# A transformer layer: masked attention followed by a gated expert feed-forward

A Trainium2 kernel in raw Bass, and a series of changes to it. Each change is traced through the code, then its result is given.

Every engine walks the same grid of batches and sixteen slots, and tables such as `PE_AT` and `DVE_AT` place the side steps in each slot, while on PE, ACT and DVE `play` also runs three main pieces per slot. On PE, `both` writes one head's scores into PSUM banks 0 to 2 (`ST + n`) and the scores for a coming head's row maxima into banks 3 to 5 (`MX + n`). ACT's `exp` turns the first into `prob`. DVE's `maxima` and `rows_max` reduce the second into `mxt`, which PE transposes, ACT scales into `negm` and SP loads into `qs`. Semaphores that count finished pieces, 48 per batch for `exp_done` and `mx_read`, order the engines.

## The inputs

The reference program's inputs, by name, type and shape:

~~~text
L0_attn_x: float32 [32, 512, 256]
L0_attn_w_qkv: float32 [768, 256]
L0_attn_b_qkv: float32 [768]
L0_attn_w_out: float32 [256, 256]
L0_attn_b_out: float32 [256]
L0_ffn_gate_W: float32 [8, 256]
L0_ffn_expert_W: float32 [8, 256, 256]
L0_ffn_out_W: float32 [256, 256]
L0_c: float32 [32, 256]
L0_wmod: float32 [256, 1536]
~~~

## The kernel

This version passes the check below. Parts that the changes do not touch are left out, as marked.

~~~python
from contextlib import ExitStack
import numpy as np
import concourse.bass as bass
from concourse import mybir
F32 = mybir.dt.float32
F16 = mybir.dt.float16
BF16 = mybir.dt.bfloat16
ALU = mybir.AluOpType
ACT = mybir.ActivationFunctionType
AX = mybir.AxisListType
P = 128
WS = 16.0
FS = 4 * WS * WS
QONE = 64.0
EPS = 1e-5
TOP_P = 0.3
SLOTS = 16
PE_AT = {
    0: [(0, "out", 0, -2), (3, "ta", 0, 1)],
    1: [(0, "out", 1, -2), (3, "mt", 1, 0)],
    2: [(0, "ta", 1, 1), (2, "pv", 3, -1)],
    3: [],
    4: [(0, "qk", 0, 1), (0, "qk", 1, 1), (1, "t2", 0, -2)],
    5: [(1, "t2", 1, -2), (1, "v", 0, 1)],
    6: [(0, "mt", 2, 0), (2, "gate", 0, -2)],
    7: [(0, "pv", 0, 0), (3, "qk", 2, 1), (3, "moe", 0, -2)],
    8: [(3, "mt", 3, 0)],
    9: [(0, "qk", 3, 1), (3, "moe", 1, -2)],
    10: [],
    11: [(0, "pv", 1, 0), (3, "moe", 2, -2)],
    12: [],
    13: [(0, "moe", 3, -2)],
    14: [(0, "v", 1, 1), (0, "mt", 0, 1)],
    15: [(0, "pv", 2, 0)],
}
BANK = {("ta", 0): 1, ("ta", 1): 0, ("mt", 1): 1, ("qk", 0): 1, ("qk", 1): 0, ("t2", 0): 1, ("t2", 1): 0,
        ("mt", 2): 0, ("v", 0): 1, ("gate", 0): 0, ("qk", 2): 0, ("moe", 0): 1, ("mt", 3): 0, ("qk", 3): 1,
        ("moe", 1): 0, ("moe", 2): 0, ("moe", 3): 1, ("mt", 0): 1, ("v", 1): 0, ("out", 0): 0, ("out", 1): 0,
        ("pv", 0): 1, ("pv", 1): 1, ("pv", 2): 0, ("pv", 3): 1}
ACT_AT = {
    0: [(2, "hf_a", 0, 1)],
    1: [(0, "hh_a", 0, 1), (2, "negm", 1, 0), (2, "hf_a", 1, 1)],
    2: [(1, "hh_a", 1, 1), (2, "ou", 3, -1)],
    4: [(0, "qk_hi", 0, 1), (0, "qk_hi", 1, 1), (1, "hf_c", 0, -2), (1, "hh_c", 0, -2), (2, "hf_c", 1, -2),
        (3, "hh_c", 1, -2)],
    5: [(2, "negm", 2, 0)],
    6: [(0, "vst", 0, 1), (1, "gate_exp", 0, -2)],
    7: [(0, "ou", 0, 0), (1, "qk_hi", 2, 1), (2, "z0", 0, -2)],
    8: [(3, "negm", 3, 0)],
    9: [(0, "qk_hi", 3, 1), (3, "oh", 0, -1), (3, "z0", 1, -2)],
    10: [(1, "oh", 1, -1)],
    11: [(2, "ou", 1, 0)],
    12: [(2, "z0", 2, -2)],
    13: [(0, "z0", 3, -2)],
    14: [(0, "vst", 1, 1), (2, "negm", 0, 1), (3, "ou", 2, 0)],
}
DVE_AT = {
    0: [(0, "rmax", 1, 0), (0, "ot", 0, -2), (3, "bn_c", 0, -2), (3, "ot", 1, -2)],
    1: [(3, "bn_c", 1, -2)],
    2: [(1, "bn_c", 2, -2), (1, "bn_c", 3, -2), (2, "ag_c", 0, -2)],
    4: [(0, "qk_lo", 0, 1), (1, "qk_lo", 1, 1), (1, "invert", 0, -1)],
    5: [(0, "rmax", 2, 0)],
    6: [(1, "gate_max", 0, -2), (3, "gate_rest", 0, -2)],
    7: [(3, "bn_a", 0, 2), (3, "bn_a", 1, 2), (3, "rmax", 3, 0)],
    8: [(0, "qk_lo", 2, 1), (0, "zs", 0, -2)],
    10: [(0, "qk_lo", 3, 1), (1, "bn_a", 2, 2), (2, "zs", 1, -2), (2, "bn_a", 3, 2)],
    11: [(0, "ag_a", 0, 2)],
    12: [(3, "zs", 2, -2)],
    13: [(1, "zs", 3, -2), (1, "rmax", 0, 1)],
}
POOL_AT = {
    0: [(0, "hl_a", 0, 2), (0, "hl_a", 1, 2), (0, "norm_c", 0, -1), (0, "xg", 0, 0), (0, "hl_c", 0, -1),
        (0, "spread", 3, 1), (0, "hl_c", 1, -1), (0, "om", 0, 0), (0, "om", 1, 0), (0, "ol", 0, 0), (0, "ol", 1, 0),
        (0, "finish", 0, -1), (0, "norm_a", 0, 3)],
    1: [(0, "finish", 1, -1), (0, "x1", 0, 0), (0, "x1", 1, 0), (0, "spread", 0, 2), (0, "spread", 1, 2)],
    6: [(0, "spread", 2, 2)],
}
SP_AT = {
    0: [(0, "store_qk", 0, 2), (0, "store_qk", 1, 2), (0, "load_a", 0, 3), (0, "load_stack", 0, 2),
        (0, "load_aug", 2, 1), (0, "load_rz", 0, 0), (0, "load_aug", 3, 1), (0, "load_stack", 1, 2),
        (0, "store_ou", 0, 1), (0, "store_qk", 3, 2), (0, "store_qk", 2, 2)],
    1: [(0, "load_stack", 2, 2), (0, "load_aug", 0, 2), (0, "store_ou", 1, 1), (0, "store_res", 0, -1),
        (0, "store_ou", 2, 1), (0, "load_gb", 0, 0), (0, "load_stack", 3, 2), (0, "load_ga", 0, 1),
        (0, "load_aug", 1, 2), (0, "store_ou", 3, 1)],
    2: [(0, "load_z", 0, 1), (0, "load_o", 0, 1)],
    3: [(0, "load_c", 0, 2), (0, "store_rz", 0, 1)],
}
PE_END = {**PE_AT, 11: [(0, "pv", 1, 0)], 12: [(3, "out", 0, -1)], 13: [(3, "out", 1, -1)], 14: [], 15: [(3, "pv", 2, 0)]}
ACT_END = {**ACT_AT, 12: [], 13: [], 14: [], 15: [(3, "ou", 2, 0)]}
DVE_END = {**DVE_AT, 12: [(3, "ot", 0, -1)], 13: [(3, "ot", 1, -1)],
           14: [(3, "bn_c", 0, -1), (3, "bn_c", 1, -1), (3, "bn_c", 2, -1), (3, "bn_c", 3, -1), (3, "ag_c", 0, -1)]}
POOL_END = {**POOL_AT, 1: [(0, "x1", 0, 0), (0, "x1", 1, 0)]}
SP_END = {0: SP_AT[0], 1: [(0, "store_ou", 1, 1), (0, "store_ou", 2, 1)]}
C_LOADS, Q_LOADS, W_LOADS, X_LOADS = 2, 3, 6, 4
SILU, SILU_T, MOD_A, WQKV, FIRST, MOD_B, WO_P, WEIGHTS, EXPERTS, GAIN, ROWS = 3, 5, 7, 13, 15, 17, 19, 27, 31, 39, 41
LATE = {("gate", 0): GAIN, ("moe", 2): ROWS}
PE_SILU_T, PE_MOD_A, PE_QKV, PE_MOD_B, PE_TURNED, PE_LATE = 1, 2, 2, 6, 7, 7
HALF = 64
PARTS = 48
MX_ROWS = 49
ST_ROWS = 50
STACK_DMAS = 4
NEG = -1e30
def build(nc, x, w_qkv, b_qkv, w_out, b_out, gate_w, expert_w, out_w, cond, wmod,
          ident_d, mask_d, kaug_d, qaug_d, sel_d, out):
    NB, S, D = x.shape
    H, HD = 16, 16
    QT = S // P
    DC = D // P
    E = gate_w.shape[0]
    HP = H // 2
    assert (S, D, QT, DC) == (512, 256, 4, 2) and E == 8
    ctx = ExitStack()
    with ctx:
        def sb(name, shape, dt):
            return ctx.enter_context(nc.sbuf_tensor(name, shape, dt))
        def sem(name):
            return ctx.enter_context(nc.semaphore(name))
        def dram(name, shape, dt):
            return nc.dram_tensor(name, shape, dt, kind="Internal").ap()
        ps = ctx.enter_context(nc.psum_tensor("ps", [P, 8, 512], F32))
        ST, MX, MISC = 0, 3, 6
        ident = sb("ident", [P, P], F32)
        mk = sb("mk", [P, 4 * P + 4 * HALF], BF16)
        wqkv_hi = sb("wqkv_hi", [P, DC, 3 * D], F16)
        wqkv_lo = sb("wqkv_lo", [P, DC, 3 * D], F16)
        wo_hi = sb("wo_hi", [P, DC, D], F16)
        wo_lo = sb("wo_lo", [P, DC, D], F16)
        moe_hi = sb("moe_hi", [P, DC, 2 * D], F16)
        moe_lo = sb("moe_lo", [P, DC, 2 * D], F16)
        gw_hi = sb("gw_hi", [P, DC, E], F16)
        gw_lo = sb("gw_lo", [P, DC, E], F16)
        bqk = sb("bqk", [P, 4], F32)
        bv = sb("bv", [P, DC], F32)
        modT = sb("modT", [P, NB, 8], F32)
        qs = sb("qs", [P, HP, S], F16)
        kz = sb("kz", [P, HP, S], F16)
        prob = sb("prob", [P, 8, 10 * P], F32)
        va = sb("va", [P, QT, H, 32], F32)
        vst = sb("vst", [P, QT, D], F32)
        mxp = sb("mxp", [P, 2, 4, 16], F32)
        mxt = sb("mxt", [P, 4, 16], F32)
        negm = sb("negm", [16, P], F16)
        xa = sb("xa", [P, QT, D], F32)
        xn_a = sb("xn_a", [P, QT, D], F32)
        st_a = sb("st_a", [P, QT, 6], F32)
        mv_a = sb("mv_a", [P, QT, 2], F32)
        ve_a = sb("ve_a", [P, QT], F32)
        nm_a = sb("nm_a", [P, QT], F32)
        rs_a = sb("rs_a", [P, QT], F32)
        hf_a = sb("hf_a", [P, DC, S], F32)
        hh_a = sb("hh_a", [P, DC, S], F16)
        hl_a = sb("hl_a", [P, DC, S], F16)
        qk_st = sb("qk_st", [P, 2, 2, S], F16)
        ou = sb("ou", [P, 4, S], F32)
        oc = sb("oc", [P, DC, S], F32)
        zc = sb("zc", [64, P], F32)
        zr = sb("zr", [64, P], F32)
        rz = sb("rz", [P, DC, S], F32)
        om = sb("om", [P, DC, S], F32)
        oh = sb("oh", [P, DC, S], F16)
        ol = sb("ol", [P, DC, S], F16)
        xc = sb("xc", [P, QT, D], F32)
        xg = sb("xg", [P, QT, D], F32)
        ga_bc = sb("ga_bc", [P, 2, D], F32)
        gb_bc = sb("gb_bc", [P, D], F32)
        ot = sb("ot", [P, QT, D], F32)
        x1 = sb("x1", [P, QT, D], F32)
        x1_last, x1_pre = xn_a, xa
        sel = rz[0:HALF].rearrange("p c t -> p (c t)")
        ga_last, gb_last = vst[:, 0:2, :], vst[:, 2, :]
        zg_l = om[:].rearrange("p c (u d) -> p (c u) d", u=2)
        xn_c = sb("xn_c", [P, QT, D], F32)
        st_c = sb("st_c", [P, QT, 6], F32)
        mv_c = sb("mv_c", [P, QT, 2], F32)
        ve_c = sb("ve_c", [P, QT], F32)
        nm_c = sb("nm_c", [P, QT], F32)
        rs_c = sb("rs_c", [P, QT], F32)
        hf_c = sb("hf_c", [P, DC, S], F32)
        res_l = hf_c[:].rearrange("p c (u d) -> p (c u) d", u=2)
        hh_c = sb("hh_c", [P, DC, S], F16)
        hl_c = sb("hl_c", [P, DC, S], F16)
        gmax = sb("gmax", [P, QT], F32)
        gsub = sb("gsub", [P, QT, E], F32)
        gexp = sb("gexp", [P, QT, E], F32)
        gsum = sb("gsum", [P, QT], F32)
        grec = sb("grec", [P, QT], F32)
        gp = sb("gp", [P, QT, E], F32)
        gtop = sb("gtop", [P, QT, E], F32)
        gcnt = sb("gcnt", [P, QT], F32)
        gcnt0 = sb("gcnt0", [P, QT], F32)
        scl = sb("scl", [P, 2, QT], F32)
        z0 = sb("z0", [P, QT, D], F32)
        zs = sb("zs", [P, QT, D], F32)
        zg = sb("zg", [P, QT, D], F32)
        res = sb("res", [P, QT, D], F32)
        neg_half = sb("neg_half", [P, QT], F32)
        spare = prob[:].rearrange("p a b -> p (a b)")
        taken = [0]
        def lend(rows, *dims):
            size = int(np.prod(dims))
            got = spare[0:rows, taken[0]:taken[0] + size]
            taken[0] += size
            if len(dims) == 2:
                got = got.rearrange("p (a b) -> p a b", a=dims[0])
            if len(dims) == 3:
                got = got.rearrange("p (a b c) -> p a b c", a=dims[0], b=dims[1])
            return got
        def rows_of(buf, rows, first, *dims):
            got = buf[:].rearrange("p a b -> p (a b)")[0:rows, first:first + int(np.prod(dims))]
            if len(dims) == 2:
                got = got.rearrange("p (a b) -> p a b", a=dims[0])
            if len(dims) == 3:
                got = got.rearrange("p (a b c) -> p a b c", a=dims[0], b=dims[1])
            return got
        wq_nat, wo_nat, ow_nat = lend(P, 6, D), lend(P, DC, D), lend(P, DC, D)
        g_nat, c_nat, wm_nat, b_raw = lend(E, D), lend(NB, D), lend(P, DC, 5 * D), lend(P, 4)
        c_exp, c_silu = lend(NB, D), lend(NB, D)
        ex_nat = rows_of(zg, P, 0, 2, DC, D)
        wg_nat = rows_of(x1, P, 0, DC, 2, D)
        mrow = rows_of(res, NB, 0, 3 * D)
        c_silu_t, bv_rep = rows_of(xn_c, P, 0, DC, NB), rows_of(xn_c, P, 64, DC, NB)
        bo_bc, g_sgn = rows_of(xn_c, NB, 128, D), rows_of(xn_c, NB, 384, 2 * D)
        g_abs = rows_of(hf_c, NB, 0, 2 * D)
        wo_p = oc[:, 0, :].rearrange("p (k d) -> p k d", k=DC)
        wo_f = zs[:, 2:4, :]
        m_nat = om[:].rearrange("p a b -> p (a b)")[:, 0:4 * P + 4 * HALF]
        ow_t = zs[:, 0:2, :]
        qk_d = dram("qk_d", [2, 2, P, 3, S], F16)
        ou_d = dram("ou_d", [4 * P, S], F32)
        rz_d = dram("rz_d", [H, S], F32)
        rows_d = dram("rows_d", [NB, 3 * D], F32)
        block = ctx.enter_context(nc.Block())
        s = {}
        def sm(name):
            if name not in s:
                s[name] = sem(name)
            return s[name]
        for name in ("ld_c", "ld_m", "ld_q", "ld_w", "ld_x", "set_dve", "set_pe", "set_act", "set_ready", "rows_stored", "kaug_loaded",
                     "xa_loaded", "lna_stats", "lna_aggr", "lna_ready", "rsa_ready", "xna_ready",
                     "ta_ready", "hfa_ready", "hha_ready", "hla_ready", "qk_ready", "qk_hi", "qk_lo",
                     "qk_stored0", "qk_stored1", "qk_stored2", "qk_stored3", "stack_loaded0", "stack_loaded1",
                     "stack_loaded2", "stack_loaded3", "mxt_ready",
                     "v_ready", "v_evicted", "va_ready", "mx_ready", "mx_read", "mt_ready", "nm_ready",
                     "aug_loaded", "st_ready", "exp_done", "pv_done", "ou_ready", "ou_stored",
                     "zc_loaded", "oc_loaded", "zr_ready", "rz_stored", "rz_loaded", "om_ready", "oh_ready",
                     "ol_ready", "out_ready", "ot_ready", "x1_ready", "xc_loaded", "ga_loaded", "xg_ready",
                     "lnc_stats", "lnc_aggr", "lnc_ready", "rsc_ready", "xnc_ready", "gb_loaded",
                     "t2_ready", "hfc_ready", "hhc_ready", "hlc_ready", "gate_ready", "gate_step", "gate_exp",
                     "scl_ready", "sel_loaded", "zb_ready", "zg_last", "res_last", "last_rows", "moe_ready", "z0_ready", "zs_ready", "zg_ready", "res_ready", "res_stored"):
            sm(name)
        def wait(eng, name, value):
            if value > 0:
                eng.wait_ge(s[name], value)
        READ = {"ta": ("hha_ready", 2), "qk": ("qk_lo", 4), "mt": ("nm_ready", 4), "t2": ("hhc_ready", 2),
                "gate": ("gate_step", 8), "moe": ("zs_ready", 4), "v": ("v_evicted", 2), "out": ("ot_ready", 2),
                "pv": ("ou_ready", 4)}
        LAST = NB - 1
        PRE = NB - 2
        TAIL = {("out", 0, PRE): (3, "mx_read", NB * 48), ("out", 1, PRE): (4, "mx_read", NB * 48),
                ("moe", 2, PRE - 1): (5, "mx_read", NB * 48), ("moe", 3, PRE - 1): (2, "exp_done", NB * 48),
                ("t2", 0, PRE): (3, "ot_ready", PRE * 2 + 1), ("t2", 1, PRE): (4, "ot_ready", PRE * 2 + 2),
                ("gate", 0, PRE): (5, "zs_ready", PRE * 4 - 1), ("out", 0, LAST): (6, "ou_ready", LAST * 4 + 3),
                ("out", 1, LAST): (7, "ou_ready", LAST * 4 + 4), ("moe", 0, PRE): (2, "zs_ready", PRE * 4),
                ("moe", 1, PRE): (0, "om_ready", NB * 2), ("moe", 2, PRE): (1, "om_ready", NB * 2),
                ("moe", 3, PRE): (3, "hhc_ready", PRE * 2 + 1), ("t2", 0, LAST): (6, "ot_ready", LAST * 2 + 1),
                ("t2", 1, LAST): (7, "ot_ready", LAST * 2 + 2), ("gate", 0, LAST): (4, "hhc_ready", PRE * 2 + 2),
                ("moe", 0, LAST): (5, "gate_step", PRE * 8 + 2), ("moe", 1, LAST): (6, "hlc_ready", NB * 2),
                ("moe", 2, LAST): (7, "hlc_ready", NB * 2), ("moe", 3, LAST): (2, "zs_ready", PRE * 4 + 1)}
        def bank_of(name, n, b):
            return TAIL[name, n, b][0] if (name, n, b) in TAIL else MISC + BANK[name, n]
        def live(b):
            return 0 <= b < NB
        def iterations(eng, one, drain=None, end=0):
            for i in range(-2, NB + end if drain else NB + 2):
                one(i)
            if drain:
                drain()
        early = ("load_a", "bn_a", "ag_a", "norm_a")
        def play(i, t, table, steps, part=None, late={}):
            for place in range(4):
                for at, name, n, off in table.get(t, []):
                    if at == place and live(i + off) and not (name in early and i + off == 0):
                        steps[name](i + off, n)
                    elif at == place and i + off == -2 and (name, n) in late:
                        late[name, n]()
                if part is not None and place < 3:
                    part(i, t, place)
        SIDE = [(t, name, n, off) for t in range(SLOTS) for at, name, n, off in sorted(PE_AT.get(t, []), key=lambda x: x[0])]
# ... lines 290 to 300 left out
        def max_at(i, t):
            return (i + 1, t - 8) if t >= 8 else (i, t + 8)
        CHUNK = [[(0, 0, 1), (1, 1, 1), (2, 2, 1), (3, 3, 1)], [(0, 1, 3), (2, 3, 1)], [(1, 2, 2)]]
        PCOL = {0: 4 * P, 1: 8 * P, 2: 7 * P}
        BLOCKS = [4, 4, 2]
        MX_AT = [(0, 5), (11, 1), (7, 1)]
        MOVES = [6, 2, 2]
        ROWS_AT = [[(0, 0, 1, 0), (1, 1, 1, 1), (2, 2, 1, 2), (3, 3, 1, 3)], [(3, 0, 3, 1), (2, 1, 1, 0)],
                   [(1, 0, 1, 0), (2, 0, 1, 1)]]
        def mask_key(u):
            return mk[:, u * P:(u + 1) * P]
        EYE = mk[:, 4 * P:4 * P + 4 * HALF]
        @block.sync
        def _(sp):
            def ld(name, dst, src, **kw):
                sp.dma_start(dst, src, **kw).then_inc(s[name], 16)
# ... lines 317 to 339 left out
            def load_a(b, _):
                wait(sp, "xna_ready", b * QT)
                sp.dma_start(xa[:], x[b].rearrange("(t p) d -> p t d", p=P)).then_inc(s["xa_loaded"], 16)
# ... lines 343 to 362 left out
            def load_aug(b, g):
                wait(sp, "nm_ready", b * 4 + g + 1)
                sp.dma_start(qs[MX_ROWS::HALF, 2 * g:2 * g + 2, :].rearrange("j a (t q) -> j (a t) q", t=QT),
                             negm[:]).then_inc(s["aug_loaded"], 16)
            def last_rows():
                wait(sp, "va_ready", NB * 4)
                src = rows_d[LAST:NB, 0:2 * D].rearrange("o (k d) -> o k d", k=2).broadcast_to([P, 2, D])
                sp.dma_start(ga_last, src).then_inc(s["last_rows"], 16)
                sp.dma_start(gb_last, rows_d[LAST:NB, 2 * D:3 * D].broadcast_to([P, D])).then_inc(s["last_rows"], 16)
# ... lines 372 to 419 left out
            def load_c(b, _):
                wait(sp, "xg_ready", b)
                sp.dma_start(xc[:], x[b].rearrange("(t p) d -> p t d", p=P)).then_inc(s["xc_loaded"], 16)
# ... lines 423 to 430 left out
            def load_gb(b, _):
                wait(sp, "zg_ready", b * 2)
                wait(sp, "rows_stored", 16)
                sp.dma_start(gb_bc[:], rows_d[b:b + 1, 2 * D:3 * D].broadcast_to([P, D])).then_inc(
                    s["gb_loaded"], 16)
            def store_res(b, _):
                wait(sp, "res_ready", (b + 1) * 2)
                sp.dma_start(out[b].rearrange("(t p) d -> p t d", p=P), res[:]).then_inc(s["res_stored"], 16)
# ... lines 439 to 452 left out
            def one(i):
                for t in range(SLOTS):
                    play(i, t, SP_END if i == PRE else SP_AT, steps)
# ... lines 456 to 458 left out
        def _(pe):
            mm = nc.tensor.matmul
            def turn(n, src, rows=P):
                return nc.tensor.transpose(ps[:, n // 4, (n % 4) * P:(n % 4) * P + rows], src, ident[0:rows, 0:rows])
# ... lines 463 to 483 left out
            def modulation_b():
                pe.wait_ge(s["ld_w"], W_LOADS * 16)
                modulation(3, 2, (4, 3))
# ... lines 487 to 495 left out
            def products(dst, pairs):
                for n, (a, b) in enumerate(pairs):
                    x_ = mm(dst, a, b, start=(n == 0), stop=(n == len(pairs) - 1))
                return x_
# ... lines 500 to 513 left out
            def halves_c(b):
                return (hh_a, hl_a) if b == LAST else (hh_c, hl_c)
            def spread_z(b):
                wait(pe, "zr_ready", b + 1)
                wait(pe, "sel_loaded", 16)
                wait(pe, "exp_done", NB * 48)
                for c in range(DC):
                    for u in range(QT):
# ... lines 522 to 547 left out
            def ta(b, n):
                dst = to("ta", n, b)
                wait(pe, "xna_ready", (b + 1) * QT)
                for t in range(QT):
                    x_ = nc.tensor.transpose(dst[:, t * P:(t + 1) * P], xn_a[:, t, n * P:(n + 1) * P], ident[:])
                x_.then_inc(s["ta_ready"], 1)
            def t2(b, n):
# ... lines 555 to 584 left out
            def mt(b, n):
                dst = to("mt", n, b)
                wait(pe, "mxt_ready", b * 4 + n + 1)
                nc.tensor.transpose(dst[0:16, 0:P], mxt[:, n, :], ident[:]).then_inc(s["mt_ready"], 1)
# ... lines 589 to 604 left out
                    t = slice(u * P, (u + 1) * P)
                    pairs = []
                    for c in range(DC):
                        pairs += [(hh_c[:, c, t], gw_hi[:, c, :]), (hh_c[:, c, t], gw_lo[:, c, :]),
                                  (hl_c[:, c, t], gw_hi[:, c, :])]
                    x_ = products(dst[:, u * E:(u + 1) * E], pairs)
                x_.then_inc(s["gate_ready"], 1)
            def moe(b, n):
                if (b, n) == (0, 0):
                    pe.wait_ge(s["set_dve"], ROWS)
                hh_c, hl_c = halves_c(b)
                dst = to("moe", n, b)
                wait(pe, "hlc_ready", (b + 1) * 2)
                t = slice(n * P, (n + 1) * P)
                pairs = []
                for c in range(DC):
                    pairs += [(hh_c[:, c, t], moe_hi[:, c, :]), (hh_c[:, c, t], moe_lo[:, c, :]),
                              (hl_c[:, c, t], moe_hi[:, c, :])]
                products(dst, pairs).then_inc(s["moe_ready"], 1)
            def score(b, h, n, m):
                rows = slice(HALF * (h % 2), HALF * (h % 2) + ST_ROWS)
                half = slice(HALF * (h % 2), HALF * (h % 2) + HALF)
                bank = ps[:, ST + n, :]
                if n == 0 and m < 2:
                    x_ = mm(bank.rearrange("p (t k) -> p t k", t=QT)[:, :, HALF * m:HALF * m + HALF], mask_key(2 + m)[half],
                            EYE[half].rearrange("p (t k) -> p t k", t=QT), start=(m == 0), stop=False)
                else:
                    kt, qt, w = CHUNK[n][m - 2 if n == 0 else m]
                    col = sum(c[2] for c in CHUNK[n][:m - 2 if n == 0 else m]) * P
                    x_ = mm(bank[:, col:col + w * P], kz[rows, h // 2, kt * P:(kt + 1) * P],
                            qs[rows, h // 2, qt * P:(qt + w) * P], start=(n > 0), stop=(n > 0 or m == 5))
                if m == (MOVES[n] if n < 2 else 1) - 1:
                    x_.then_inc(s["st_ready"], 1)
            def row_score(b, pos, h, n, m):
                rows = slice(HALF * (h % 2), HALF * (h % 2) + MX_ROWS)
                half = slice(HALF * (h % 2), HALF * (h % 2) + HALF)
                bank = ps[:, MX + n, :]
                if n == 0 and m < 2:
                    x_ = mm(bank.rearrange("p (t k) -> p t k", t=QT)[:, :, HALF * m:HALF * m + HALF], mask_key(m)[half],
                            EYE[half].rearrange("p (t k) -> p t k", t=QT), start=(m == 0), stop=False)
                else:
                    qt, kt, w, col = ROWS_AT[n][m - 2 if n == 0 else m]
                    x_ = mm(bank[:, col * P:(col + w) * P], qs[rows, h // 2, qt * P:(qt + 1) * P],
                            kz[rows, h // 2, kt * P:(kt + w) * P], start=(n > 0), stop=(n > 0 or m == 5))
                if m == MOVES[n] - 1:
                    x_.then_inc(s["mx_ready"], 1)
            def both(i, t, n):
                bm, pos = max_at(i, t)
                hm = pos ^ 1
                if live(i):
                    if (i, t, n) == (0, 0, 0):
                        pe.wait_ge(s["set_dve"], EXPERTS)
                    if t % 4 == 0 and n == 0:
                        wait(pe, "aug_loaded", (i * 4 + t // 4 + 1) * 16)
                    wait(pe, "exp_done", i * 48 + 3 * t + n - 1)
                if live(bm):
                    if pos % 4 == 0 and n == 0:
                        wait(pe, f"stack_loaded{pos // 4}", (bm + 1) * STACK_DMAS * 16)
                    wait(pe, "mx_read", bm * 48 + 3 * pos + n - 1)
                for m in range(MOVES[n]):
                    if live(i) and not (n == 2 and m == 1):
                        score(i, t, n, m)
                    if live(bm):
                        row_score(bm, pos, hm, n, m)
            def weigh(b, g):
                dst = to("pv", g, b)
                wait(pe, "exp_done", b * 48 + 12 * (g + 1))
                wait(pe, "va_ready", b * 4 + g + 1)
                for kt in range(QT):
                    w = (QT - 1 - kt) * P
                    for j in range(4):
                        h = 4 * g + j
                        x_ = mm(dst[32 * j:32 * j + 32, kt * P:(kt + 1) * P], va[:, kt, h, :],
                                prob[:, h % 8, kt * P:(kt + 1) * P], start=(kt == 0), stop=(kt == QT - 1))
                    if w:
                        for j in range(4):
                            h = 4 * g + j
                            mm(dst[32 * j:32 * j + 32, (kt + 1) * P:S], va[:, kt, h, :],
                               prob[:, h % 8, PCOL[kt]:PCOL[kt] + w], start=False, stop=False)
                x_.then_inc(s["pv_done"], 1)
            def qk_first(b, n):
                if (b, n) == (0, 0):
                    modulation_b()
                qk(b, n)
                if (b, n) == (0, 1):
                    turn_weights()
            steps = dict(ta=ta, t2=t2, qk=qk_first, v=v_, mt=mt, out=out_, gate=gate, moe=moe, pv=weigh)
            def drain():
                weigh(LAST, 3)
                moe(PRE - 1, 2)
                moe(PRE - 1, 3)
                t2(PRE, 0)
                t2(PRE, 1)
                spread_z(LAST)
                gate(PRE, 0)
                out_(LAST, 0)
                out_(LAST, 1)
                for n in range(QT):
                    moe(PRE, n)
                t2(LAST, 0)
                t2(LAST, 1)
                gate(LAST, 0)
                for n in range(QT):
                    moe(LAST, n)
            def one(i):
                for t in range(SLOTS):
                    if (i, t) == (-1, 8):
                        experts()
                        pe.wait_ge(s["set_dve"], WEIGHTS)
                        pe.wait_ge(s["set_ready"], 2)
                        pe.wait_ge(s["kaug_loaded"], 64)
                    play(i, t, PE_END if i == LAST else PE_AT, steps, both, late)
            iterations(pe, one, drain)
        @block.scalar
        def _(act):
# ... lines 720 to 723 left out
            def exp(b, h, n):
# ... lines 725 to 728 left out
                nc.scalar.activation(prob[:, h % 8, at:at + w], ps[:, ST + n, 0:w], ACT.Exp,
                                     scale=1.0 / FS).then_inc(s["exp_done"], 1)
            def turned(name, ready, mod, hf, hh_, hf_sem, hh_sem, hl_sem, users):
                def full(b, n):
# ... lines 733 to 763 left out
            def negm_(b, n):
                wait(act, "mt_ready", b * 4 + n + 1)
                wait(act, "aug_loaded", (b * 4 + n) * 16)
                nc.scalar.activation(negm[:], ps[0:16, MISC + BANK["mt", n], 0:P], ACT.Copy,
                                     scale=-1.0 / FS).then_inc(s["nm_ready"], 1)
# ... lines 769 to 774 left out
            def sums_out(b, g):
                wait(act, "pv_done", b * 4 + g + 1)
                if g == 0:
                    wait(act, "ou_stored", b * 64)
                nc.scalar.activation(ou[:, g, :], ps[:, MISC + BANK["pv", g], :], ACT.Copy).then_inc(s["ou_ready"], 1)
            def gate_exp(b, _):
                wait(act, "gate_step", b * 8 + 2)
                wait(act, "gate_step", b * 8)
                nc.scalar.activation(gexp[:], gsub[:], ACT.Exp, scale=1.0 / WS).then_inc(s["gate_exp"], 1)
            def o_hi(b, c):
                wait(act, "om_ready", b * 2 + c + 1)
                wait(act, "out_ready", b * 2)
                wait(act, "ol_ready", b * 2)
                nc.scalar.activation(oh[:, c, :], om[:, c, :], ACT.Copy).then_inc(s["oh_ready"], 1)
            def one(i):
                if i == 0:
                    act.wait_ge(s["set_dve"], WEIGHTS)
                for t in range(SLOTS):
                    play(i, t, ACT_END if i == LAST else ACT_AT, steps, lambda i, t, n: live(i) and exp(i, t, n))
# ... lines 794 to 799 left out
            def last_sums():
                act.wait_ge(s["ou_ready"], NB * 4)
                act.wait_ge(s["om_ready"], LAST * 2)
                for j in range(2, 4):
                    act.dma_start(oc[6 + j // 2::8, j % 2, :], ou[32 * j:32 * j + HD, 3, :]).then_inc(s["oc_loaded"], 16)
# ... lines 805 to 824 left out
        def _(dve):
            v = nc.vector
            k = [0]
            def step(ins):
                k[0] += 1
                ins.then_inc(s["set_dve"], 1)
                dve.wait_ge(s["set_dve"], k[0])
# ... lines 832 to 863 left out
            def ot_(b, n):
                wait(dve, "out_ready", b * 2 + n + 1)
                wait(dve, "ga_loaded", (b + 1) * 16)
                wait(dve, "x1_ready", b * 2)
                v.tensor_tensor(ot[:, 2 * n:2 * n + 2, :], ps[:, bank_of("out", n, b), :].rearrange("p (u d) -> p u d", u=2),
                                ga_bc[:, 0:1, :].broadcast_to([P, 2, D]), ALU.mult).then_inc(s["ot_ready"], 1)
            def zs_(b, n):
                wait(dve, "z0_ready", b * 4 + n + 1)
                wait(dve, "zg_ready", b * 2)
                v.scalar_tensor_tensor(zs[:, n, :], ps[:, bank_of("moe", n, b), D:2 * D], scl[:, 1, n:n + 1], z0[:, n, :],
                                       ALU.mult, ALU.add).then_inc(s["zs_ready"], 1)
            def did(b, m):
                wait(dve, "gate_step", b * 8 + m)
            def spread8(a):
                return a[:].rearrange("p (t o) -> p t o", o=1).broadcast_to([P, QT, E])
# ... lines 879 to 884 left out
            def gate_sum(b, _):
                wait(dve, "gate_exp", b + 1)
                v.tensor_reduce(gsum[:], gexp[:], AX.X, ALU.add).then_inc(s["gate_step"], 1)
                did(b, 3)
                v.reciprocal(grec[:], gsum[:]).then_inc(s["gate_step"], 1)
            def gate_p(b, _):
                did(b, 4)
                v.tensor_tensor(gp[:], gexp[:], spread8(grec), ALU.mult).then_inc(s["gate_step"], 1)
                did(b, 5)
                v.tensor_scalar(gtop[:], gp[:], TOP_P, None, ALU.is_gt).then_inc(s["gate_step"], 1)
            def gate_count(b, _):
                did(b, 6)
                v.tensor_reduce(gcnt[:], gtop[:], AX.X, ALU.add).then_inc(s["gate_step"], 1)
                did(b, 7)
                v.tensor_scalar(gcnt0[:], gcnt[:], -1.0 / WS, float(E) / WS, ALU.mult, ALU.add).then_inc(s["gate_step"], 1)
# ... lines 900 to 906 left out
            def gate_rest(b, _):
                gate_sum(b, 0)
                gate_p(b, 0)
                gate_count(b, 0)
                gate_scale(b, 0)
            def maxima(b, pos, n):
                g, h = pos // 4, pos ^ 1
                at = (h % 2) * 2 + h % 4 // 2
                wait(dve, "mx_ready", b * 48 + 3 * pos + n + 1)
                bank = ps[:, MX + n, 0:BLOCKS[n] * P]
                first, apart = MX_AT[n]
                v.tensor_reduce(mxp[:, g % 2, at, first:first + apart * (BLOCKS[n] - 1) + 1:apart],
                                bank.rearrange("p (m k) -> p m k", k=P), AX.X, ALU.max).then_inc(s["mx_read"], 1)
            def rows_max(b, g):
                wait(dve, "mx_read", b * 48 + 12 * (g + 1))
                wait(dve, "mt_ready", b * 4 + g - 3)
                v.tensor_reduce(mxt[:, g, :], mxp[:, g % 2].rearrange("p h (m k) -> p (h m) k", k=4), AX.X,
                                ALU.max).then_inc(s["mxt_ready"], 1)
            def invert(b, _):
                wait(dve, "zc_loaded", b * 16 + (64 if b == LAST else 16))
                wait(dve, "rz_stored", b * 16)
                v.reciprocal(zr[:], zc[:]).then_inc(s["zr_ready"], 1)
            steps = dict(
                bn_a=stats(xa, st_a, "xa_loaded", 16, "lna_stats", "xna_ready"),
                bn_c=stats(x1, st_c, "x1_ready", 2, "lnc_stats", "xnc_ready"),
                ag_a=aggregate(st_a, mv_a, ve_a, nm_a, ("lna_stats", "lna_aggr", "lna_ready"), "xna_ready", "rsa_ready"),
                ag_c=aggregate(st_c, mv_c, ve_c, nm_c, ("lnc_stats", "lnc_aggr", "lnc_ready"), "xnc_ready", "rsc_ready"),
                qk_lo=qk_lo, ot=ot_, zs=zs_, gate_max=gate_max, gate_rest=gate_rest, gate_sum=gate_sum, gate_p=gate_p,
                gate_count=gate_count, gate_scale=gate_scale, invert=invert, rmax=rows_max)
            dve.wait_ge(s["ld_c"], C_LOADS * 16)
            dve.wait_ge(s["set_act"], 1)
# ... lines 938 to 946 left out
            for t in range(QT):
                steps["bn_a"](0, t)
            steps["ag_a"](0, 0)
            def mods(bank, first):
# ... lines 951 to 955 left out
            def split(hi, lo, src):
                step(v.tensor_scalar(hi, src, WS, None, ALU.mult))
                step(v.scalar_tensor_tensor(lo, src, WS, hi, ALU.mult, ALU.subtract))
# ... lines 959 to 1002 left out
            def split_experts():
                dve.wait_ge(s["set_pe"], PE_LATE + 1)
                for c in range(DC):
                    split(moe_hi[:, c, :], moe_lo[:, c, :], ps[:, 2 - c, :])
                assert k[0] == EXPERTS
            def gate_bias():
                dve.wait_ge(s["set_pe"], PE_LATE + 3)
                step(v.tensor_tensor(bo_bc, ps[0:NB, MISC + BANK["moe", 2], 0:D], bo_bc, ALU.add))
                step(v.tensor_tensor(mrow[:, D:2 * D], g_abs[:, 0:D], bo_bc, ALU.mult))
                assert k[0] == ROWS
            late = {("gate_rest", 0): gains, ("zs", 2): gate_bias}
            def qk_lo_first(b, n):
                if (b, n) == (0, 0):
# ... lines 1016 to 1021 left out
            def one(i):
                for t in range(SLOTS):
                    bm, pos = max_at(i, t)
                    play(i, t, DVE_END if i == LAST else DVE_AT, steps, lambda i, t, n: live(bm) and maxima(bm, pos, n), late)
            def last_om(c):
                b = LAST
# ... lines 1028 to 1032 left out
            def last_ot(n):
# ... lines 1034 to 1036 left out
                wait(dve, "x1_ready", b * 2)
                v.tensor_tensor(ot[:, 2 * n:2 * n + 2, :], ps[:, bank_of("out", n, b), :].rearrange("p (u d) -> p u d", u=2),
                                ga_last[:, 0:1, :].broadcast_to([P, 2, D]), ALU.mult).then_inc(s["ot_ready"], 1)
            def last_hf(n):
                b = LAST
                wait(dve, "hhc_ready", b * 2 + n + 1)
                v.tensor_scalar(hf_a[:, n, :], ps[:, bank_of("t2", n, b), :], modT[:, b, 4 + n:5 + n],
                                modT[:, b, 6 + n:7 + n], ALU.mult, ALU.add).then_inc(s["hfc_ready"], 1)
            def last_ol(c):
                b = LAST
                wait(dve, "oh_ready", b * 2 + c + 1)
                wait(dve, "out_ready", b * 2)
                v.tensor_tensor(ol[:, c, :], om[:, c, :], oh[:, c, :], ALU.subtract).then_inc(s["ol_ready"], 1)
            def last_x1(n):
                b = LAST
                wait(dve, "ot_ready", b * 2 + n + 1)
                wait(dve, "xg_ready", b + 1)
                v.tensor_tensor(x1_last[:, 2 * n:2 * n + 2, :], ot[:, 2 * n:2 * n + 2, :], xg[:, 2 * n:2 * n + 2, :],
                                ALU.add).then_inc(s["x1_ready"], 1)
            def last_xn(t):
# ... lines 1057 to 1062 left out
            def last_hl(n):
                wait(dve, "hfc_ready", LAST * 2 + n + 1)
                wait(dve, "hhc_ready", LAST * 2 + n + 1)
                v.tensor_tensor(hl_a[:, n, :], hf_a[:, n, :], hh_a[:, n, :], ALU.subtract).then_inc(s["hlc_ready"], 1)
            def last_finish(n):
# ... lines 1068 to 1073 left out
                t = slice(2 * n, 2 * n + 2)
                v.tensor_tensor(zg_l[:, t, :], zs[:, t, :], gb_last.rearrange("p (o d) -> p o d", o=1).broadcast_to([P, 2, D]),
                                ALU.mult).then_inc(s["zg_last"], 1)
                wait(dve, "zg_last", 1)
                v.tensor_tensor(res_l[:, t, :], zg_l[:, t, :], x1_last[:, t, :], ALU.add).then_inc(s["res_last"], 1)
            def drain():
# ... lines 1080 to 1090 left out
                for t in range(QT):
                    steps["bn_c"](LAST, t)
                steps["ag_c"](LAST, 0)
                last_xn(2)
# ... lines 1095 to 1109 left out
        def _(pool):
# ... lines 1111 to 1138 left out
            def o_lo(b, c):
                wait(pool, "oh_ready", b * 2 + c + 1)
                wait(pool, "out_ready", b * 2)
                q.tensor_tensor(ol[:, c, :], om[:, c, :], oh[:, c, :], ALU.subtract).then_inc(s["ol_ready"], 1)
            def add_bias(b, _):
                wait(pool, "xc_loaded", (b + 1) * 16)
                wait(pool, "ga_loaded", (b + 1) * 16)
                wait(pool, "x1_ready", b * 2)
                q.tensor_tensor(xg[:], xc[:], ga_bc[:, 1:2, :].broadcast_to([P, QT, D]), ALU.add).then_inc(s["xg_ready"], 1)
            def residual(b, n):
# ... lines 1149 to 1155 left out
                else:
                    wait(pool, "res_ready", b * 2)
                q.tensor_tensor(x1_[:, 2 * n:2 * n + 2, :], ot[:, 2 * n:2 * n + 2, :], xg[:, 2 * n:2 * n + 2, :],
                                ALU.add).then_inc(s["x1_ready"], 1)
            def last_x1(n):
                b = LAST
                wait(pool, "ot_ready", b * 2 + n + 1)
                wait(pool, "xg_ready", b + 1)
                q.tensor_tensor(x1_last[:, 2 * n:2 * n + 2, :], ot[:, 2 * n:2 * n + 2, :], xg[:, 2 * n:2 * n + 2, :],
                                ALU.add).then_inc(s["x1_ready"], 1)
            def finish(b, n):
# ... lines 1167 to 1170 left out
                t = slice(2 * n, 2 * n + 2)
                q.tensor_tensor(zg[:, t, :], zs[:, t, :], gb_bc[:].rearrange("p (o d) -> p o d", o=1).broadcast_to([P, 2, D]),
                                ALU.mult).then_inc(s["zg_ready"], 1)
                wait(pool, "zg_ready", b * 2 + n + 1)
                wait(pool, "res_stored", b * 16)
                q.tensor_tensor(res[:, t, :], zg[:, t, :], x1_[:, t, :], ALU.add).then_inc(s["res_ready"], 1)
            def one(i):
                for t in range(SLOTS):
                    play(i, t, POOL_END if i == PRE else POOL_AT, steps)
            steps = dict(
                norm_a=lambda b, _: norm(b, xa, xn_a, ve_a, nm_a, rs_a, "lna_ready", "rsa_ready", "xna_ready", "ta_ready"),
                norm_c=lambda b, _: norm(b, x1_pre if b == PRE else x1, xn_c, ve_c, nm_c, rs_c, "lnc_ready", "rsc_ready", "xnc_ready", "t2_ready"),
                hl_a=lo_part("hfa_ready", "hha_ready", "hla_ready", hf_a, hh_a, hl_a, [("v_ready", 2), ("qk_ready", 4)]),
# ... lines 1184 to 1196 left out
            def last_finish(n):
# ... lines 1198 to 1203 left out
                t = slice(2 * n, 2 * n + 2)
                q.tensor_tensor(zg[:, t, :], zs[:, t, :], gb_last.rearrange("p (o d) -> p o d", o=1).broadcast_to([P, 2, D]),
                                ALU.mult).then_inc(s["zg_ready"], 1)
                wait(pool, "zg_ready", b * 2 + n + 1)
# ... lines 1208 to 1220 left out
_INS = ["L0_attn_x", "L0_attn_w_qkv", "L0_attn_b_qkv", "L0_attn_w_out", "L0_attn_b_out", "L0_ffn_gate_W",
        "L0_ffn_expert_W", "L0_ffn_out_W", "L0_c", "L0_wmod"]
def constants():
# ... lines 1224 to 1227 left out
    eye = np.tile(np.where(row[:, None] == np.arange(HALF)[None, :], 1.0, 0.0), (1, 4))
# ... lines 1229 to 1235 left out
def kernel(**inputs):
# ... lines 1237 to 1241 left out
    args = [nc.dram_tensor(f"in_{name}", a.shape, mybir.dt.from_np(a.dtype), kind="ExternalInput").ap()
            for name, a in arrays.items()]
    shape = arrays["L0_attn_x"].shape
    out = nc.dram_tensor("out_0", shape, F32, kind="ExternalOutput").ap()
# ... lines 1246 to 1249 left out
~~~

## The check

Each version is built for the chip and then run in the instruction-level simulator with its race detector on. The run must end, and the outputs must be finite and agree with the reference within bounds. A version can fail by a data race (a PSUM bank conflict among them), a semaphore race, a deadlock, NaN or inf, wrong values, a read of memory that it has not written, or a refusal by the build. The simulator fills memory that was never written with NaN and refuses most reads of bytes that still belong to an earlier tile.

## Change 1, to the kernel above

~~~diff
--- before.py
+++ after.py
@@ -656,11 +656,11 @@
                         pe.wait_ge(s["set_dve"], EXPERTS)
                     if t % 4 == 0 and n == 0:
                         wait(pe, "aug_loaded", (i * 4 + t // 4 + 1) * 16)
-                    wait(pe, "exp_done", i * 48 + 3 * t + n - 1)
+                    wait(pe, "exp_done", i * 48 + 3 * t + n - 2)
                 if live(bm):
                     if pos % 4 == 0 and n == 0:
                         wait(pe, f"stack_loaded{pos // 4}", (bm + 1) * STACK_DMAS * 16)
-                    wait(pe, "mx_read", bm * 48 + 3 * pos + n - 1)
+                    wait(pe, "mx_read", bm * 48 + 3 * pos + n - 2)
                 for m in range(MOVES[n]):
                     if live(i) and not (n == 2 and m == 1):
                         score(i, t, n, m)
~~~

In `both`, PE's waits on `exp_done` and `mx_read` ahead of `score` and `row_score` are each lowered by one count. Two things are to be checked: whether the lowered `exp_done` count still covers the `exp` that read bank `ST + n` for the preceding head, and whether the lowered `mx_read` count still covers the `maxima` that read bank `MX + n` at the preceding position.

ACT's `one` calls `exp(i, t, n)` in order of t and n, and each call ends in `.then_inc(s["exp_done"], 1)`. So `exp(b, h, n)` brings the count to b·48 + 3h + n + 1. Bank `ST + n`, which `score(i, t, n, m)` overwrites, was read by `exp(i, t - 1, n)`, at count i·48 + 3(t − 1) + n + 1 = i·48 + 3t + n − 2. For t = 0 the reader is head 15 of batch i − 1, again i·48 + n − 2. The Trainium skill's PSUM page states that ScalarE and VectorE queues are strict FIFO and that an attached increment fires on completion. The lowered count therefore names exactly the read that must be over.

DVE's `one` takes `bm, pos` from the same `max_at` and calls `maxima` for n = 0, 1, 2, one `mx_read` each. Bank `MX + n` was read by `maxima(bm, pos - 1, n)`, at bm·48 + 3·pos + n − 2, the lowered value. At the first head and first position the values are −2, −1 and 0, which `wait` skips, since no `exp` or `maxima` has gone before. The set-up reads of banks 1 and 2 in `split_experts` end at `set_dve` count `EXPERTS`, for which `both` still waits at its first head.

Verdict: it passes the check.

Result: the version passed the check.

## Change 2, on top of change 1

~~~diff
--- before.py
+++ after.py
@@ -660,7 +660,7 @@
                 if live(bm):
                     if pos % 4 == 0 and n == 0:
                         wait(pe, f"stack_loaded{pos // 4}", (bm + 1) * STACK_DMAS * 16)
-                    wait(pe, "mx_read", bm * 48 + 3 * pos + n - 2)
+                    wait(pe, "mx_read", bm * 48 + 3 * pos + n - 1)
                 for m in range(MOVES[n]):
                     if live(i) and not (n == 2 and m == 1):
                         score(i, t, n, m)
~~~

In `both`, the `mx_read` wait goes back to `n - 1`, while the `exp_done` wait stays at `n - 2`. Two things are to be checked: whether every `maxima` counted by the raised `mx_read` wait can finish without matmuls PE issues after that wait, and whether `exp_done` at `n - 2` means `exp` has finished reading bank `ST + n` before `score` overwrites it.

`maxima(b, pos, n)` brings `mx_read` to b·48 + 3·pos + n + 1. The raised wait thus names `maxima` 1 of position pos − 1 for n = 0, `maxima` 2 of pos − 1 for n = 1, and `maxima` 0 of pos itself for n = 2. Each waits for the `mx_ready` of its own bank, raised by the last `row_score` of that piece; even the third was issued by the call of `both` with n = 0 in the same slot.

DVE runs its list in order, so entries ahead of these `maxima` count too. In slot 0, `ot` 1 at place 3 needs `out` 1, which PE issues in slot 1 at place 0; the next `maxima` is first wanted in slot 1 with n = 2. In slot 6, `gate_max` at place 1 needs `gate` from place 2; `maxima` 1 behind it is first wanted in slot 7. The kernel above has the same `mx_read` wait with a stricter `exp_done` wait and runs to its end, so no other entry leaves an awaited `maxima` without its matmuls.

For `exp_done`, the last reader of bank `ST + n` is `exp(i, t - 1, n)`, number i·48 + 3(t − 1) + n + 1 = i·48 + 3t + n − 2 on ACT's in-order queue. The wait asks for that number, so the read is finished before `score` writes.

Verdict: it passes the check.

Result: the version passed the check.

## Change 3, on top of change 1

~~~diff
--- before.py
+++ after.py
@@ -656,7 +656,7 @@
                         pe.wait_ge(s["set_dve"], EXPERTS)
                     if t % 4 == 0 and n == 0:
                         wait(pe, "aug_loaded", (i * 4 + t // 4 + 1) * 16)
-                    wait(pe, "exp_done", i * 48 + 3 * t + n - 2)
+                    wait(pe, "exp_done", i * 48 + 3 * t + n - 1)
                 if live(bm):
                     if pos % 4 == 0 and n == 0:
                         wait(pe, f"stack_loaded{pos // 4}", (bm + 1) * STACK_DMAS * 16)
~~~

In `both`, the `exp_done` wait goes back to `n - 1`, while the `mx_read` wait stays at `n - 2`. Two things are to be checked: whether `mx_read` at `n - 2` means `maxima` has finished reading bank `MX + n` before `row_score` overwrites it, and whether every `exp` counted by the raised `exp_done` wait can finish without matmuls PE issues after that wait.

DVE calls `maxima` for n = 0, 1, 2 at each position, and each adds one to `mx_read` on completion. The last reader of bank `MX + n` before `row_score` is `maxima(bm, pos - 1, n)`, number bm·48 + 3(pos − 1) + n + 1 = bm·48 + 3·pos + n − 2. VectorE's queue is strict FIFO, so reaching the awaited value means that this read is over.

The `exp_done` wait at n − 1 names `exp` 1 of head t − 1 for n = 0, `exp` 2 of head t − 1 for n = 1, and `exp` 0 of head t for n = 2. The scores for the last come from `both` with n = 0 in the same slot, issued ahead of the wait.

ACT's side steps also go first. `hf_c` 1 in slot 4, at place 2, stands before `exp` 2 of head 4 and takes `t2` 1, which PE has at place 1 of slot 5; `play` runs that entry before `both(i, 5, 1)`, the first call to want this `exp`. `prob[:, h % 8` is reused at head 8, and `pv` 0, which reads heads 0 to 3, stands in slot 7. The kernel above has the same `exp_done` wait with a stricter `mx_read` wait and runs to its end, so no awaited `exp` needs a later matmul.

Verdict: it passes the check.

Result: the version passed the check.
